# Filler transposes on the tensor engine in the last batch of the self-attention and cross-attention phases

A Trainium2 kernel in raw Bass, reviewed for correctness before it was run.

## The reference

~~~python
import numpy as np
import jax
import jax.numpy as jnp
def _softmax(x, axis=-1):
    return jax.nn.softmax(x, axis=axis)
def _gelu(x):
    return jax.nn.gelu(x, approximate=True)
def _silu(x):
    return jax.nn.silu(x)
def _sigmoid(x):
    return jax.nn.sigmoid(x)
def _layernorm(x, axis=-1, eps=1e-05):
    m = jnp.mean(x, axis=axis, keepdims=True)
    v = jnp.var(x, axis=axis, keepdims=True)
    return (x - m) / jnp.sqrt(v + eps)
def _scatter_add(tgt, idx, src, axis=0):
    return tgt.at[idx].add(src)
def _segment_sum(src, seg, n):
    return jax.ops.segment_sum(src, seg, n)
kernel_name = 'mk_pixart_seq_d1_seqx_r2_87c654'
def setup_inputs(seed: int=0):
    np.random.seed(seed)
    _w = jnp.asarray
    def _rec_inputs():
        import jax
        import jax.numpy as jnp
        _rk = jax.random.key(seed)
        x = -0.0002928 + 1 * jax.random.normal(jax.random.fold_in(_rk, 1), (16, 224, 512), jnp.float32)
        _lenS = 224 - jax.random.randint(jax.random.fold_in(_rk, 7), (16,), 0, max(1, 224 // 4) + 1, jnp.int32)
        _lenS2 = 750 - jax.random.randint(jax.random.fold_in(_rk, 8), (16,), 0, max(1, 750 // 4) + 1, jnp.int32)
        cond_1024 = 0.0061147 + 1.02565 * jax.random.normal(jax.random.fold_in(_rk, 11), (16, 512), jnp.float32)
        _ctx_1024P = jax.random.normal(jax.random.fold_in(_rk, 12), (16, 16, 512), jnp.float32)
        _ctx_1024c = jax.random.dirichlet(jax.random.fold_in(_rk, 512), 0.3 * jnp.ones((16,), jnp.float32), (16, 750))
        _ctx_1024t = jnp.einsum('bsk,bkd->bsd', _ctx_1024c, _ctx_1024P)
        _ctx_1024t = _ctx_1024t * jax.lax.rsqrt(jnp.mean(jnp.square(_ctx_1024t)) + 1e-12) * 0.953939
        ctx_1024 = -0.00265004 + 0.998804 * (_ctx_1024t + 0.3 * jax.random.normal(jax.random.fold_in(_rk, 612), (16, 750, 512), jnp.float32))
        return (x, cond_1024, ctx_1024)
    x, cond_1024, ctx_1024 = _rec_inputs()
    def _L0_xcond_setup():
        import jax, jax.numpy as jnp
        import numpy as np
        LN_EPS = 1e-06
        def _ln(x):
            mu = jnp.mean(x, axis=-1, keepdims=True)
            var = jnp.var(x, axis=-1, keepdims=True)
            return (x - mu) * jax.lax.rsqrt(var + LN_EPS)
        key = jax.random.key(seed)
        H, NH = (512, 16)
        B, N, S = (4, 512, 77)
        MLP = int(H * 4.0)
        ks = jax.random.split(key, 20)
        s = 1.0 / np.sqrt(H)
        return {'x': jax.random.normal(ks[0], (B, N, H), jnp.float32), 'c': jax.random.normal(ks[1], (B, H), jnp.float32), 'context': jax.random.normal(ks[2], (B, S, H), jnp.float32), 'W_mod': jax.random.normal(ks[3], (H, 6 * H), jnp.float32) * s, 'b_mod': jnp.zeros((6 * H,), jnp.float32), 'W_qkv': jax.random.normal(ks[4], (H, 3 * H), jnp.float32) * s, 'b_qkv': jnp.zeros((3 * H,), jnp.float32), 'W_proj': jax.random.normal(ks[5], (H, H), jnp.float32) * s, 'b_proj': jnp.zeros((H,), jnp.float32), 'W_qc': jax.random.normal(ks[6], (H, H), jnp.float32) * s, 'b_qc': jnp.zeros((H,), jnp.float32), 'W_kvc': jax.random.normal(ks[7], (H, 2 * H), jnp.float32) * s, 'b_kvc': jnp.zeros((2 * H,), jnp.float32), 'W_cproj': jax.random.normal(ks[8], (H, H), jnp.float32) * s, 'b_cproj': jnp.zeros((H,), jnp.float32), 'W_mlp1': jax.random.normal(ks[9], (H, MLP), jnp.float32) * s, 'b_mlp1': jnp.zeros((MLP,), jnp.float32), 'W_mlp2': jax.random.normal(ks[10], (MLP, H), jnp.float32) * (1.0 / np.sqrt(MLP)), 'b_mlp2': jnp.zeros((H,), jnp.float32)}
    _L0_xcond_all = _L0_xcond_setup()
    _L0_xcond_in = {k: v for k, v in _L0_xcond_all.items() if k in ('W_mod', 'b_mod', 'W_qkv', 'b_qkv', 'W_proj', 'b_proj', 'W_qc', 'b_qc', 'W_kvc', 'b_kvc', 'W_cproj', 'b_cproj', 'W_mlp1', 'b_mlp1', 'W_mlp2', 'b_mlp2')}
    del _L0_xcond_all
    return {'x': x, 'cond_1024': cond_1024, 'ctx_1024': ctx_1024, 'L0_xcond_W_mod': _L0_xcond_in['W_mod'], 'L0_xcond_b_mod': _L0_xcond_in['b_mod'], 'L0_xcond_W_qkv': _L0_xcond_in['W_qkv'], 'L0_xcond_b_qkv': _L0_xcond_in['b_qkv'], 'L0_xcond_W_proj': _L0_xcond_in['W_proj'], 'L0_xcond_b_proj': _L0_xcond_in['b_proj'], 'L0_xcond_W_qc': _L0_xcond_in['W_qc'], 'L0_xcond_b_qc': _L0_xcond_in['b_qc'], 'L0_xcond_W_kvc': _L0_xcond_in['W_kvc'], 'L0_xcond_b_kvc': _L0_xcond_in['b_kvc'], 'L0_xcond_W_cproj': _L0_xcond_in['W_cproj'], 'L0_xcond_b_cproj': _L0_xcond_in['b_cproj'], 'L0_xcond_W_mlp1': _L0_xcond_in['W_mlp1'], 'L0_xcond_b_mlp1': _L0_xcond_in['b_mlp1'], 'L0_xcond_W_mlp2': _L0_xcond_in['W_mlp2'], 'L0_xcond_b_mlp2': _L0_xcond_in['b_mlp2']}
def reference(x, cond_1024, ctx_1024, L0_xcond_W_mod, L0_xcond_b_mod, L0_xcond_W_qkv, L0_xcond_b_qkv, L0_xcond_W_proj, L0_xcond_b_proj, L0_xcond_W_qc, L0_xcond_b_qc, L0_xcond_W_kvc, L0_xcond_b_kvc, L0_xcond_W_cproj, L0_xcond_b_cproj, L0_xcond_W_mlp1, L0_xcond_b_mlp1, L0_xcond_W_mlp2, L0_xcond_b_mlp2):
    import jax
    import jax.numpy as jnp
    def _L0_xcond_ref(x, c, context, W_mod, b_mod, W_qkv, b_qkv, W_proj, b_proj, W_qc, b_qc, W_kvc, b_kvc, W_cproj, b_cproj, W_mlp1, b_mlp1, W_mlp2, b_mlp2):
        import jax, jax.numpy as jnp
        import numpy as np
        LN_EPS = 1e-06
        def _ln(x):
            mu = jnp.mean(x, axis=-1, keepdims=True)
            var = jnp.var(x, axis=-1, keepdims=True)
            return (x - mu) * jax.lax.rsqrt(var + LN_EPS)
        B, N, H = x.shape
        NH = 16
        hd = H // NH
        scale = hd ** (-0.5)
        c_proj = jax.nn.silu(c) @ W_mod + b_mod
        shift_a, scale_a, gate_a, shift_m, scale_m, gate_m = jnp.split(c_proj, 6, axis=-1)
        def modulate(t, shift, sc):
            return t * (1 + sc[:, None]) + shift[:, None]
        x_norm = modulate(_ln(x), shift_a, scale_a)
        qkv = x_norm @ W_qkv + b_qkv
        q, k, v = jnp.split(qkv, 3, axis=-1)
        q = q.reshape(B, N, NH, hd).transpose(0, 2, 1, 3)
        k = k.reshape(B, N, NH, hd).transpose(0, 2, 1, 3)
        v = v.reshape(B, N, NH, hd).transpose(0, 2, 1, 3)
        attn_w = jax.nn.softmax(jnp.einsum('bhqd,bhkd->bhqk', q, k) * scale, axis=-1)
        attn_out = jnp.einsum('bhqk,bhkd->bhqd', attn_w, v)
        attn_out = attn_out.transpose(0, 2, 1, 3).reshape(B, N, H)
        attn_out = attn_out @ W_proj + b_proj
        x = x + gate_a[:, None] * attn_out
        S = context.shape[1]
        q_c = _ln(x) @ W_qc + b_qc
        kv_c = _ln(context) @ W_kvc + b_kvc
        k_c, v_c = jnp.split(kv_c, 2, axis=-1)
        q_c = q_c.reshape(B, N, NH, hd).transpose(0, 2, 1, 3)
        k_c = k_c.reshape(B, S, NH, hd).transpose(0, 2, 1, 3)
        v_c = v_c.reshape(B, S, NH, hd).transpose(0, 2, 1, 3)
        c_attn_w = jax.nn.softmax(jnp.einsum('bhqd,bhsd->bhqs', q_c, k_c) * scale, axis=-1)
        c_attn_out = jnp.einsum('bhqs,bhsd->bhqd', c_attn_w, v_c)
        c_attn_out = c_attn_out.transpose(0, 2, 1, 3).reshape(B, N, H)
        c_attn_out = c_attn_out @ W_cproj + b_cproj
        x = x + c_attn_out
        x_norm2 = modulate(_ln(x), shift_m, scale_m)
        h = jax.nn.gelu(x_norm2 @ W_mlp1 + b_mlp1)
        h = h @ W_mlp2 + b_mlp2
        x = x + gate_m[:, None] * h
        return x
    x = _L0_xcond_ref(x, cond_1024, ctx_1024, L0_xcond_W_mod, L0_xcond_b_mod, L0_xcond_W_qkv, L0_xcond_b_qkv, L0_xcond_W_proj, L0_xcond_b_proj, L0_xcond_W_qc, L0_xcond_b_qc, L0_xcond_W_kvc, L0_xcond_b_kvc, L0_xcond_W_cproj, L0_xcond_b_cproj, L0_xcond_W_mlp1, L0_xcond_b_mlp1, L0_xcond_W_mlp2, L0_xcond_b_mlp2)
    return x
_drawn_inputs = setup_inputs
def setup_inputs(seed=0):
    import zlib
    import numpy as np
    out = dict(_drawn_inputs(seed))
    spreads = {'L0_xcond_b_mod': (0.0, 0.1),
     'L0_xcond_b_qkv': (0.0, 0.1),
     'L0_xcond_b_proj': (0.0, 0.1),
     'L0_xcond_b_qc': (0.0, 0.571),
     'L0_xcond_b_kvc': (0.0, 0.1),
     'L0_xcond_b_cproj': (0.0, 0.1),
     'L0_xcond_b_mlp1': (0.0, 0.1),
     'L0_xcond_b_mlp2': (0.0, 0.1)}
    factors = {}
    for name, (base, spread) in spreads.items():
        noise = np.random.default_rng([zlib.crc32(name.encode()), seed]).standard_normal(out[name].shape)
        drawn = base * np.exp(spread * noise) if base else spread * noise
        out[name] = jnp.asarray(drawn.astype(out[name].dtype))
    for name, factor in factors.items():
        out[name] = (out[name] * factor).astype(out[name].dtype)
    return out
~~~

## The kernel before

This version passed the check below.

Parts that the change does not touch are left out, as marked.

~~~python
from contextlib import ExitStack
import concourse.bass as bass
from concourse import mybir
ALU = mybir.AluOpType
ACT = mybir.ActivationFunctionType
F32 = mybir.dt.float32
F32R = mybir.dt.float32r
AX_X = mybir.AxisListType.X
P = 128
B, N, H = 16, 224, 512
S = 750
NH, HD = 16, 32
MLP = 4 * H
KC = H // P
HPG = P // HD
QT, QN = 2, N // 2
ST, SN = 6, S // 6
SHALF = (4 * SN, 2 * SN)
CROWS = 112
TERMS = 3
SCALE = float(HD) ** -0.5
EPS = 1e-6
GT = 4
GN = GT * P
GR = 3
SHIFT_A, SCALE_A, GATE_A, SHIFT_M, SCALE_M, GATE_M = range(6)
class Batch:
    def __init__(self, c, i=0):
        self.c, self.i = c, i
        self.par = c % 2
    def plus(self, d):
        return Batch(self.c + d, self.i)
    def index(self):
        return self.i * 2 + self.c
    def n(self, per, k):
        return self.i * (2 * per) + (self.c * per + k)
    def pair(self, per, k=0):
        return self.i * per + ((self.c // 2) * per + k)
def wait(eng, sem, value):
    if not (isinstance(value, int) and value <= 0):
        eng.wait_ge(sem, value)
def product(pe, out, lhs, rhs, first, last):
    pe.matmul(out, lhs[0], rhs[1], start=first, stop=False)
    pe.matmul(out, lhs[1], rhs[0], start=False, stop=False)
    return pe.matmul(out, lhs[0], rhs[0], start=False, stop=last)
def keep_warm(pe, bank, ident, count):
    for _ in range(count):
        pe.transpose(bank[:, 0:P], ident[:], ident[:])
def alloc(nc, ctx, phase):
    def sb(name, shape, dt=F32):
        return ctx.enter_context(nc.sbuf_tensor(f"{phase}_{name}", shape, dt))
    def ps(name, shape=(P, 512)):
        return ctx.enter_context(nc.psum_tensor(f"{phase}_{name}", list(shape), F32))
    sems = []
    def sem(name):
        sems.append(nc.alloc_semaphore(f"{phase}_{name}"))
        return sems[-1]
    def clear():
        nc.clear_and_free_semaphores(sems)
        nc.all_engine_barrier()
    ctx.callback(clear)
    return sb, ps, sem
class Room:
    def __init__(self, nc, phase, at, end):
        self.nc, self.phase, self.at, self.end = nc, phase, at, end
    def take(self, name, shape, dt=F32):
        words = 1
        for n in shape[1:]:
            words *= n
        at, self.at = self.at, self.at + (4 * words + 31) // 32 * 32
        assert self.at <= self.end
        return self.nc.alloc_sbuf_tensor_at(f"{self.phase}_{name}", list(shape), dt, offset=at)
class Seam:
    def __init__(self, sem, bkv):
        self.bkv, self.bkv_in = bkv, sem("bkv_in")
        self.cT_ps, self.cT_h, self.cT_l = sem("cT_ps"), sem("cT_h"), sem("cT_l")
        self.k_ps, self.k_h, self.k_l = sem("k_ps"), sem("k_h"), sem("k_l")
        self.v_ps, self.v_done = sem("v_ps"), sem("v_done")
        self.k_stacked, self.q_stacked = ([sem(f"{x}_stacked{g}") for g in range(2)] for x in "kq")
        self.c_loaded = [sem(f"c_loaded{half}") for half in range(2)]
        self.x1_out, self.qc_out = sem("x1_out"), sem("qc_out")
        self.ones_set = sem("ones_set")
def load_tiles(eng, c_in, src, t0, t1, done):
    for p0, p1 in ((0, CROWS), (CROWS, SN)):
# ... lines 85 to 98 left out
SBUF_END = 224 * 1024
KHALVES = ((0, 376), (376, S - 376))
def self_phase(nc, x, cond_t, w_mod, b_mod, w_qkv, b_qkv_t, w_proj, b_proj, w_qc, b_qc_t, gates, x1, qc, mod_t,
               context, w_kvc, b_kvc_t, wqkv, wqkv_raw, wkv, wkv_raw, c_in, seam, ident, neg_half, eps):
    with ExitStack() as ctx:
        sb, ps, sem = alloc(nc, ctx, "self")
# ... lines 105 to 115 left out
        ROWS = TERMS * HD + 2
# ... lines 117 to 166 left out
        sc_ps = [ps(f"sc_ps{i}") for i in range(2)]
        st_ps = [ps(f"st_ps{i}") for i in range(2)]
        pj_ps = [ps(f"pj_ps{i}") for i in range(2)]
        tx_ps = ps("tx_ps")
        or_ps = ps("or_ps")
        R0 = 256
# ... lines 173 to 203 left out
        MOD = (SHIFT_A, SCALE_A, GATE_A, GATE_M, SHIFT_M, SCALE_M)
        mod_raw = [w[:, i] for w in (wm, wm_gates, wm_mlp) for i in range(2)]
        MOD_BANK = (sc_ps[0], sc_ps[1], or_ps, pj_ps[1], pj_ps[0], pj_ps[1])
        FIRST_TX = (tx_ps, or_ps)
        CHUNKS = [(wqkv_raw[:, k, at:at + H], wqkv[0][:, k, at:at + H], wqkv[1][:, k, at:at + H], f)
# ... lines 209 to 211 left out
        WEIGHTS = {"k": 0, "q": KC, "v": 2 * KC, "p": 3 * KC, "c": 4 * KC}
        STACK = 16 * HPG * TERMS
        LAG = 6
        block = ctx.enter_context(nc.Block())
        FILL = [[("c", 1, 1), ("k", 0, 0)], [("k", 0, 1)], [("k", 1, 0)], [("k", 1, 1)],
# ... lines 217 to 219 left out
        END = {B - 2: [[("c", 1, 1, B - 5), ("k", 0, 0, B - 1)], [("k", 0, 1, B - 1)], [("k", 1, 0, B - 1)], [("k", 1, 1, B - 1)],
# ... lines 221 to 231 left out
        STATS_AT = ({4: (0, 1, 2), 5: (3, 4, 5)}, {NH + 3: range(ST)})
        INVERSE_AT, MEAN_AT = (6, NH + 5), (7, NH + 7)
        NORMAL_AT = ({7: (0,), 8: (1,), 9: (2,), 10: (3,), 11: (4, 5)}, {NH + 11: (0, 1, 2), NH + 12: (3, 4, 5)})
        TILES_AT = {12: (0,), 13: (1,), 14: (2, 3), 15: (4, 5)}
        WKV_AT = (9, 10, 11, 12, 14, 15, NH, NH + 1)
        V_AT = {15: 0, NH: 1, NH + 1: 2, NH + 2: 3, NH + 3: 4, NH + 4: 5}
        K_AT = {NH + 5: 0, NH + 7: 1, NH + 8: 2, NH + 12: 3, NH + 13: 4, NH + 14: 5, NH + 15: 6}
        KEEP_K_AT = {NH + 6: 0, NH + 9: 1, NH + 10: 2, NH + 12: 3, NH + 13: 4, NH + 14: 5, NH + 15: 6}
# ... lines 240 to 253 left out
        USERS = [[(kind, o.c) for b in range(-1, B + 1) for h in range(NH) for kind, c, part, o in fills(Batch(b), h, "kqvpc")
                  if c == bank and part == 0] + [("c", B - 1)] for bank in range(2)]
        def bank_free(kind, c, o):
            i = USERS[c].index((kind, o.c))
# ... lines 258 to 266 left out
        def tile_bank(o, t):
            return (st_ps + sc_ps)[t % 4] if o else pj_ps[t % 2]
        def tile_bank_free(o, t):
            if o == 0:
# ... lines 271 to 280 left out
        HIGH_O = {1: 1, 5: 2, 8: 3}
        LOW_O = {2: 1, 6: 2, 9: 3}
# ... lines 283 to 425 left out
        def _(pe):
            def trans(src, c, ready, b, done, bank=tx_ps):
                pe.wait_ge(ready, b.n(2, 2))
                for k in range(2):
                    for t in range(QT):
                        at = k * N + t * QN
                        last = pe.transpose(bank[:, at:at + QN], src[:, t, (2 * c + k) * P:(2 * c + k + 1) * P], ident[0:QN, 0:QN])
                last.then_inc(done, 1)
            def weights_ready(kind, c, part, o, k):
# ... lines 435 to 466 left out
            def turn_maxima(b, g, old):
# ... lines 468 to 476 left out
                else:
                    pe.wait_ge(m_row, b.n(KC, g))
                pe.transpose(tx_ps[0:HPG * QT, 0:QN], nmax[:, g % 2].rearrange("p j t -> p (j t)"), ident[0:QN, 0:QN]).then_inc(m_ps, 1)
            def score_t(b, h):
                g, j = h // HPG, h % HPG
# ... lines 482 to 488 left out
                for kt in range(QT):
                    last = pe.matmul(st_ps[h % 2][0:QN, kt * N:(kt + 1) * N], kst[:, b.par, j, g, kt * QN:(kt + 1) * QN],
                                     qst[:, b.par, g, j, :], start=True, stop=True)
                last.then_inc(turned, 1)
# ... lines 493 to 549 left out
            def turn_context(o, t):
                pe.wait_ge(chat_c, o * ST + t + 1)
                pe.wait_ge(*tile_bank_free(o, t))
                for k in range(KC):
                    last = pe.transpose(tile_bank(o, t)[:, k * SN:(k + 1) * SN], c_in[:, t, k * P:(k + 1) * P], ident[0:SN, 0:SN])
                last.then_inc(seam.cT_ps, 1)
            def cross_v(t):
# ... lines 557 to 562 left out
                                   tuple(w[:, k, H:2 * H] for w in wkv), k == 0, k == KC - 1)
                last.then_inc(seam.v_ps, 1)
            def cross_k(i):
                g, (c0, cn) = i // 2, KHALVES[i % 2]
                pe.wait_ge(*k_bank_free(i))
                pe.wait_ge(seam.cT_l, ST)
                if i == 0:
                    pe.wait_ge(wkv_l, 2 * KC)
                for k in range(KC):
                    last = product(pe, k_bank(i)[:, 0:cn], tuple(w[:, k, g * P:(g + 1) * P] for w in wkv),
                                   tuple(c[:, k, c0:c0 + cn] for c in seam.cT), k == 0, k == KC - 1)
                last.then_inc(seam.k_ps, 1)
            def modulation_rows(i):
                for k in range(KC):
                    if i < 2 and k % 2 == 0:
                        pe.wait_ge(first_in[i][k // 2], 16)
                    elif k == 0:
                        pe.wait_ge(wm_in[i - 2], 16)
                    last = pe.matmul(MOD_BANK[i][0:B, :], silu[:, k], mod_raw[i][:, k], start=k == 0, stop=k == KC - 1)
                last.then_inc(mod_ps, 1)
            def turn_rows(bank, src, done):
                for n in range(2):
                    for k in range(KC):
                        at = (n * KC + k) * B
                        last = pe.transpose(bank[:, at:at + B], src(n, k), ident[0:B, 0:B])
                last.then_inc(done, 1)
            def body(b, att, nxt, prv, old):
                for h in range(NH):
                    for o, l in late(b, h, att, prv):
                        score_t(o, l)
                    work = fills(b, h, "kqvpc")
                    for f in work[0:1]:
                        fill(b, *f)
                    if h % HPG == HPG - 1 and att:
                        turn_maxima(b, h // HPG, old)
                    if h < NH - 1 and att:
                        score(b, h + 1)
                    if h == NH - 1 and nxt:
                        score(b.plus(1), 0)
                    for f in work[1:]:
                        fill(b, *f)
                    if seam_step(b, h) in V_AT:
                        cross_v(V_AT[seam_step(b, h)])
                    if seam_step(b, h) in K_AT:
                        cross_k(K_AT[seam_step(b, h)])
                    if b.c == 1 and h in (13, 14):
                        pe.wait_ge(proj_done, h - 12)
                        modulation_rows(h - 9)
                    for o, g in late_group(b, h, att, prv):
                        pv(o, g)
                        sums(o, g)
                    for _, c, _, o in fills(b, h, ("tx",)):
                        turn_x(b, c, o)
                    for t in TILES_AT.get(seam_step(b, h), ()):
                        turn_context(0, t)
                    for _, c, _, o in fills(b, h, ("ty",)):
                        turn_y(b, c, o, att)
                    if b.c == 0 and h == NH - 1:
                        pe.wait_ge(v_done, Batch(1).n(2, 2))
                        modulation_rows(3)
                    if b.c == 1 and h == 15:
                        pe.wait_ge(mlp_rows, 2)
                        turn_rows(pj_ps[1], lambda n, k: wm_mlp[0:B, n, 0, k * P:(k + 1) * P], mod_turned)
            pe.wait_ge(silu_done, 1)
            modulation_rows(0)
            pe.wait_ge(shaped, 1)
            trans(x_in, 0, xhat1, Batch(0), xT_ps, FIRST_TX[0])
            modulation_rows(1)
            trans(x_in, 1, xhat1, Batch(0), xT_ps, FIRST_TX[1])
            pe.wait_ge(bm_in, 16)
            turn_rows(st_ps[1], lambda n, k: bm[:, (SHIFT_M + n) * H + k * P:(SHIFT_M + n) * H + (k + 1) * P], bm_turned)
            pe.wait_ge(mod_rows, 2)
            turn_rows(st_ps[0], lambda n, k: vt[0:B, 0, n, k * P:(k + 1) * P], mod_turned)
            keep_warm(pe, pj_ps[0], ident, 16)
            start = Batch(-1)
            for h in range(NH):
                for f in fills(start, h, "kqvpc"):
                    fill(start, *f)
                if h in (6, 8):
                    turn_x(start, h // 2 - 3, Batch(1))
            modulation_rows(2)
            score(Batch(0), 0)
            bodies(body)
            end, last = Batch(B + 1), Batch(B - 1)
            fill(end, "c", 1, 1, last.plus(-1))
            turn_y(end, 0, last, False)
            cross_k(2 * KC - 1)
            turn_y(end, 1, last, False)
            for t in range(4):
                turn_context(1, t)
            fill(end, "c", 0, 0, last)
            turn_context(1, 4)
            fill(end, "c", 0, 1, last)
            turn_context(1, 5)
            fill(end, "c", 1, 0, last)
            fill(end, "c", 1, 1, last)
        @block.vector
        def _(dve):
            def stats(b, src, ready, value, st, mv, s_stats, s_mv):
                for t in range(QT):
                    wait(dve, ready, value(t))
                    last = dve.bn_stats(st[:, t], src[:, t])
                last.then_inc(s_stats, 1)
                dve.wait_ge(s_stats, b.n(1, 1))
                dve.memset(turn[:], 0.0)
                for t in range(QT):
                    last = dve.bn_aggr(mv[:, t], st[:, t])
                last.then_inc(s_mv, 1)
            def neg_mean(b, mv, rs, nm, s_rstd, s_nmr):
                dve.wait_ge(s_rstd, b.n(1, 1))
                dve.scalar_tensor_tensor(out=nm[:], in0=mv[:, :, 0], scalar=-1.0, in1=rs[:], op0=ALU.mult, op1=ALU.mult).then_inc(s_nmr, 1)
            def modulate(b, c):
                bank = FIRST_TX[c] if b.c == 0 else tx_ps
                if c == 0:
                    wait(dve, xT_l, b.n(2, 0))
                dve.wait_ge(xT_ps, b.n(2, c + 1))
                for k in range(2):
                    m = 2 * c + k
                    last = dve.tensor_scalar(xv[:, m], bank[:, k * N:(k + 1) * N], mod_t[:, KC + m, b.c:b.c + 1],
                                             mod_t[:, m, b.c:b.c + 1], ALU.mult, ALU.add)
                last.then_inc(xT_v, 1)
            def lows(b, c, high, low, bias, first_chunk, dst):
                dve.wait_ge(high, b.n(2, c + 1))
                for m in range(2):
                    last = dve.scalar_tensor_tensor(out=dst[1][:, 2 * c + m], in0=pj_ps[c][:, m * N:(m + 1) * N],
                                                    scalar=bias[:, first_chunk + m:first_chunk + m + 1],
                                                    in1=dst[0][:, 2 * c + m].bitcast(F32), op0=ALU.add, op1=ALU.subtract)
                last.then_inc(low, 1)
            def add_bias(b, t):
                dve.wait_ge(proj_ps, b.n(2, t + 1))
                wait(dve, x1_out, b.n(32, 0))
                if b.c == 0:
# ... lines 695 to 700 left out
            def low_y(b, c):
                dve.wait_ge(yT_h, b.n(2, c + 1))
                dve.tensor_tensor(yT[1][:, 2 * c:2 * c + 2], tx_ps[:, 0:2 * N].rearrange("p (m n) -> p m n", m=2),
                                  yT[0][:, 2 * c:2 * c + 2].bitcast(F32), ALU.subtract).then_inc(yT_l, 1)
            def low_wkv(i):
# ... lines 706 to 739 left out
            def split_maxima(b, g):
                turned = tx_ps[0:HPG * QT, 0:QN]
                dve.wait_ge(m_ps, b.n(KC, g + 1))
                wait(dve, m_in, b.n(32 * KC, 32 * g))
# ... lines 744 to 762 left out
            def body(b, att, nxt, prv, old):
                z, y2, far_b = b.plus(-1), b.plus(-2), b.plus(2)
                for h in range(NH):
# ... lines 766 to 808 left out
                    if seam_step(b, h) in WKV_AT:
                        low_wkv(WKV_AT.index(seam_step(b, h)))
                    for t in TILES_AT.get(seam_step(b, h), ()):
                        low_context(0, t)
                    for o in range(2):
                        for t in STATS_AT[o].get(seam_step(b, h), ()):
                            stats_context(o, t)
                        if seam_step(b, h) == max(STATS_AT[o]):
# ... lines 817 to 835 left out
            def keep_first_modulation():
                dve.wait_ge(mod_turned, 1)
                dve.tensor_copy(mod_t[:, 0:2 * KC], st_ps[0][:, 0:2 * KC * B].rearrange("p (m b) -> p m b", b=B)).then_inc(mod_done, 1)
                dve.wait_ge(mod_done, 1)
            def columns(bank):
                return bank[:, 0:2 * KC * B].rearrange("p (m b) -> p m b", b=B)
            def keep_bias():
                dve.wait_ge(bm_turned, 1)
                dve.tensor_copy(bm_t[:, 0:KC], columns(st_ps[1])[:, 0:KC])
                dve.tensor_scalar(bm_t[:, KC:2 * KC], columns(st_ps[1])[:, KC:2 * KC], 1.0, None, ALU.add).then_inc(bm_kept, 1)
            def keep_modulation():
                dve.wait_ge(mod_turned, 2)
# ... lines 848 to 907 left out
        def _(act):
# ... lines 909 to 958 left out
            def exps(b, h):
# ... lines 960 to 962 left out
                wait(act, pv_done, b.n(KC, g if j else g - 1))
                act.activation(prT[:, slot(h)], st_ps[h % 2][0:QN, 0:QT * N].rearrange("p (k t) -> p k t", k=QT), ACT.Exp).then_inc(exped, 1)
            def high_o(b, g):
                if g == 0:
# ... lines 967 to 969 left out
            def highs_y(b, c):
                wait(act, c_ps, b.n(2, 0))
                act.wait_ge(yT_ps, b.n(2, c + 1))
                act.copy(yT[0][:, 2 * c:2 * c + 2], tx_ps[:, 0:2 * N].rearrange("p (m n) -> p m n", m=2)).then_inc(yT_h, 1)
            def evict(kind, c, part, o):
                if kind == "k" and part == 1:
# ... lines 976 to 995 left out
            def body(b, att, nxt, prv, old):
                z, y2 = b.plus(-1), b.plus(-2)
                for h in range(NH):
# ... lines 999 to 1022 left out
                    if seam_step(b, h) == 1:
                        load_context(0)
                    for t in NORMAL_AT[0].get(seam_step(b, h), ()):
                        normalize_context(0, t)
                    for t in TILES_AT.get(seam_step(b, h), ()):
                        high_context(0, t)
                    if seam_step(b, h) + 1 in WKV_AT:
# ... lines 1030 to 1032 left out
                    if seam_step(b, h) in V_AT:
                        keep_v(V_AT[seam_step(b, h)])
                    for t in NORMAL_AT[1].get(seam_step(b, h), ()):
                        normalize_context(1, t)
            def high_w(i):
# ... lines 1038 to 1072 left out
        def _(pool):
# ... lines 1074 to 1107 left out
            def body(b, att, nxt, prv, old):
                a, z, y2, far_b = b.plus(1), b.plus(-1), b.plus(-2), b.plus(2)
                for h in range(NH):
# ... lines 1111 to 1136 left out
                    if b.c == B and h == 13:
                        rstd(z, mv2, ve2, rs2, mvs2, vareps2, rstd2)
                        pool.wait_ge(rstd2, z.n(1, 1))
            pool.memset(ident[:], 0.0)
            pool.memset(neg_half[:], -0.5)
            pool.memset(eps[:], EPS).then_inc(filled, 1)
            pool.memset(ones[:], 1.0).then_inc(constant, 1)
            pool.wait_ge(filled, 1)
            pool.affine_select(out=ident[:], in_=ident[:], compare_op=ALU.not_equal, fill=1.0, base=0,
                               pattern=[[-1, P]], channel_multiplier=1).then_inc(shaped, 1)
            pool.wait_ge(shaped, 1)
# ... lines 1148 to 1160 left out
EARLY_PIECES = 12
BANKS = ("sc0", "sc1", "sc2", "even", "tr0", "tr1", "odd", "or")
# ... lines 1163 to 1208 left out
def cross_phase(nc, ctx_in_dram, qc, o_dram, wkv, c_in, seam, pieces, ident, neg_half, eps, sems, banks, lead):
    sem = lambda name: sems(f"cross_{name}")
    ROWS = TERMS * HD + 2
# ... lines 1212 to 1237 left out
    *sc_ps, even_ps, tr0_ps, tr1_ps, odd_ps, or_ps = banks
    tr_ps = (tr0_ps, tr1_ps)
    R0 = 256
    w_in = lead.w_in
# ... lines 1242 to 1251 left out
    maxed, m_least, m_ps, m_h, m_row, m_in = (sem(s) for s in ("maxed", "m_least", "m_ps", "m_h", "m_row", "m_in"))
    st_ps, exped, pre_summed, p_summed, constant = (sem(s) for s in ("st_ps", "exped", "pre_summed", "p_summed", "constant"))
    pv_done, inverted = lead.pv_done, lead.inverted
    sum_ps, o_done, o_out = lead.sum_ps, lead.o_done, lead.o_out
    STACK, QSTACK = 16 * HPG * TERMS, 16 * TERMS
    UNITS = (((0, 0, SHALF[0], 0),), ((1, 0, SHALF[0], 0),), ((0, SHALF[0], SHALF[1], 0), (1, SHALF[0], SHALF[1], SHALF[1])))
    FILL = [[("k", 0, 0)], [("k", 0, 1)], [("k", 1, 0)], [("k", 1, 1)], [("k", 2, 0)], [("k", 2, 1)], [], [("v", 0)],
            [("k", 3, 0)], [("v", 1)], [("k", 3, 1), ("c", 0), ("c", 1)], [("v", 2), ("c", 2)], [("v", 3)], [("v", 4), ("c", 3)],
            [("c", 4)], [("v", 5), ("c", 5)]]
    PV_EARLY, TILE_EARLY = (6, 14), (("c", 0), ("c", 4))
    ORDER = [f for step in FILL for f in step]
    LAG = 6
    def last_step(b, h):
        return (b.c - (B - 1)) * NH + h
    CPROJ_AT = {11: 0, 12: 1, 13: 2, 14: 3}
    HIGH_O_AT, LOW_O_AT = {8: (2,), 9: (3,), 10: (0, 1)}, {8: (2,), 9: (3,), 10: (0, 1)}
    O_ORDER = (2, 3, 0, 1)
    HIGH_AT = {6: (0, 1), 7: (2, 3), 11: (4, 5), 12: (6, 7), 13: (8, 9), 14: (10, 11)}
    LOW_AT = {7: (0, 1), 8: (2, 3), 12: (4, 5), 13: (6, 7), 14: (8, 9), 15: (10, 11)}
    BIAS_X_AT = {11: (0, 1), 12: (2, 3)}
    RESIDUAL_AT, INVERSE_AT, MEAN_AT, NORM_AT = ({at + t: t for t in range(GT)} for at in (12, 12, 13, 13))
    TURN_X_AT = {NH - 1: (0, 1), NH: (2,), NH + 1: (3,)}
    MODULATE_AT = {NH + t: t for t in range(GT)}
    SPLIT_X_AT = NH + 5
# ... lines 1276 to 1283 left out
    OF = {"k": 1, "v": 1, "c": 2}
# ... lines 1285 to 1292 left out
    TURN_BANK = (0, 1, 1, 1)
    STATS_AT = (1, 2, 4, 6, 7, 9)
    def latest(b, parity, count):
        mine = [(b.plus(-1), f) for f in ORDER[parity::2] if b.c > 0 and exists(b.plus(-1), f[0])]
        mine += [(b, f) for f in ORDER[:count][parity::2] if exists(b, f[0])]
        return evicted(*mine[-1]) if mine else (v_done, ST)
    def bank_free(b, fill):
# ... lines 1300 to 1313 left out
    def here(b):
        return b.plus(-2)
    def bank(h, c):
        return tr_ps[(h + c) % 2]
    def late(b, h, att, prv):
        if h >= LAG:
# ... lines 1320 to 1343 left out
    MID_PARTS, END_PARTS = {}, {}
# ... lines 1345 to 1351 left out
    def sync(sp):
# ... lines 1353 to 1357 left out
        def load_q(b, g):
            wait(sp, st_ps, b.n(3 * NH, 3 * HPG * (g + 1) - 3 * NH))
            if b.c == B - 1 and g == 0:
                sp.wait_ge(seam.qc_out, 32 * B)
# ... lines 1362 to 1364 left out
        def stack_k(b, g, heads=range(HPG)):
            sp.wait_ge(k_l, b.n(2 * KC, 2 * g + 2))
            wait(sp, st_ps, b.n(3 * NH, 3 * HPG * (g + 1) - 3 * NH))
            for j in heads:
                for r, s in enumerate((0, 1, 0)):
# ... lines 1370 to 1387 left out
        def load_first_x():
            sp.wait_ge(st_ps, 3 * (NH * (B - 1) + HPG))
            for t in range(GT):
                sp.dma_start(lead.x2[:, t], lead.x1[t * P:(t + 1) * P]).then_inc(lead.first_x[t], 16)
# ... lines 1392 to 1426 left out
    def tensor(pe):
        def fill_(body_b, fill, halves=(0, 1)):
# ... lines 1429 to 1433 left out
            if kind == "c":
                t, = where
                wait(pe, chat, here(b).n(ST, t + 1))
                for k in range(KC):
                    last = pe.transpose(place(body_b, fill)[:, k * SN:(k + 1) * SN], c_in[:, t, k * P:(k + 1) * P], ident[0:SN, 0:SN])
                last.then_inc(cT_ps, 1)
            if kind == "k":
# ... lines 1441 to 1458 left out
        def turn_maxima(b, g):
            pe.wait_ge(m_least, b.n(KC, g + 1))
            wait(pe, m_row, b.n(KC, g))
            pe.wait_ge(*turn_bank_free(b, g))
            pe.transpose(turn_bank(b, g)[0:HPG * QT, 0:QN], nmax[:, g % 2], ident[0:QN, 0:QN]).then_inc(m_ps, 1)
        def score(b, h, u):
            g, j = h // HPG, h % HPG
# ... lines 1466 to 1475 left out
        def score_t(b, h, c):
# ... lines 1477 to 1482 left out
            for m in range(2):
                kt = 2 * c + m
                last = pe.matmul(bank(h, c)[0:SN, m * N:(m + 1) * N], kst[g][j][:, kt * SN:(kt + 1) * SN],
                                 qst[g][:, j, :], start=True, stop=True)
            last.then_inc(st_ps, 1)
        def pv(b, g):
            pe.wait_ge(exped, b.n(3 * NH, 3 * HPG * (g + 1)))
# ... lines 1490 to 1527 left out
            if 0 in halves and t == 0:
                pe.wait_ge(v_done, ST * B)
                pe.wait_ge(w_l, KC)
            if 0 in halves and t == 1:
                pe.wait_ge(m_row, KC * (B - 1) + 3)
            if 0 in halves and t > 1:
                pe.wait_ge(lead.x2_done, t - 1)
            for i, k in [(i, k) for i, k in enumerate(O_ORDER) if i // 2 in halves]:
                if t == 0:
                    pe.wait_ge(lead.oT_l, i + 1)
                last = product(pe, (even_ps, odd_ps)[t % 2][:], tuple(v[:, k, t * P:(t + 1) * P] for v in lead.oT),
                               tuple(w[:, k] for w in lead.wcp), i == 0, i == KC - 1)
            if 1 in halves:
                last.then_inc(lead.cp_ps, 1)
        def first_trans(t):
            if t == 0:
                pe.wait_ge(maxed, NH * 3 * B)
            pe.wait_ge(lead.xhat, t + 1)
            for k in range(KC):
                last = pe.transpose(lead.turned[t][:, k * P:(k + 1) * P], lead.x2[:, GT + t, k * P:(k + 1) * P], ident[:])
            last.then_inc(lead.xT_ps, 1)
        def body(b, att, nxt, prv):
            a = b.plus(1)
            for h in range(NH):
                step = last_step(b, h)
                cproj_due, steady = CPROJ_AT.get(step), step < 0
                for o, l in late(b, h, att, prv):
                    score_t(o, l, 0)
                for o, g in late_group(b, h, att, prv) if h in PV_EARLY and steady else ():
                    pv(o, g)
                for f, o in fill_at(b, h, "c") if h in PV_EARLY else ():
                    fill_(o, f)
                for f, o in fill_at(b, h, "kv"):
                    fill_(o, f, (0,))
                if cproj_due is not None:
                    first_cproj(cproj_due, (0,))
                for o, l in late(b, h, att, prv):
                    score_t(o, l, 1)
                if h < NH - 1 and att:
                    score(b, h + 1, 0)
                if h == NH - 1 and nxt:
                    score(a, 0, 0)
                for f, o in fill_at(b, h, "kv"):
                    fill_(o, f, (1,))
                if cproj_due is not None:
                    first_cproj(cproj_due, (1,))
                if step in MID_PARTS:
                    product_parts(*MID_PARTS[step])
                if h % HPG == HPG - 1 and att:
                    turn_maxima(b, h // HPG)
                for o, l in late(b, h, att, prv):
                    score_t(o, l, 2)
                for u in (1, 2):
                    if h < NH - 1 and att:
                        score(b, h + 1, u)
                    if h == NH - 1 and nxt:
                        score(a, 0, u)
                for f, o in fill_at(b, h, "c") if h not in PV_EARLY else ():
                    if f in TILE_EARLY:
                        fill_(o, f)
                for o, g in late_group(b, h, att, prv) if h not in PV_EARLY and steady else ():
                    pv(o, g)
                    sums(o, g)
                for o, g in late_group(b, h - 1, att, prv) if h - 1 in PV_EARLY and steady else ():
                    sums(o, g)
                if step in END_PARTS:
                    product_parts(*END_PARTS[step])
                for f, o in fill_at(b, h, "c") if h not in PV_EARLY else ():
                    if f not in TILE_EARLY:
                        fill_(o, f)
                for t in TURN_X_AT.get(last_step(b, h), ()):
                    first_trans(t)
        for u in range(3):
            score(Batch(0), 0, u)
        bodies(pe, body)
    def vector(dve):
        def stats(b, t):
            if b.c == 2:
                dve.wait_ge(seam.c_loaded[t // 3], 96)
            else:
                dve.wait_ge(c_loaded[t], here(b).n(32, 0))
            dve.bn_stats(st[:, t], c_in[:, t]).then_inc(stats_done, 1)
        def aggregate(b, half):
            at = range(3 * half, 3 * half + 3)
            dve.wait_ge(stats_done, here(b).n(ST, 3 * half + 3))
            dve.memset(turn[:], 0.0)
# ... lines 1614 to 1691 left out
        def body(b, att, nxt, prv):
            a = b.plus(1)
            for h in range(NH):
# ... lines 1695 to 1716 left out
                for o, g in divided(b, h, att, prv, 2) if step < 24 else ():
                    invert(o, g)
                for g in LOW_O_AT.get(step, ()):
                    first_low_o(g)
                if step in MODULATE_AT:
# ... lines 1722 to 1734 left out
    def scalar(act):
# ... lines 1736 to 1781 left out
        def exps(b, h, c):
            act.wait_ge(st_ps, b.n(3 * NH, 3 * h + c + 1))
            if b.c == 0 and h == 0 and c == 0:
                act.wait_ge(seam.x1_out, 32 * B)
            if c == 0 and not last_slot(b, h):
# ... lines 1787 to 1790 left out
                else:
                    wait(act, p_summed, b.n(NH, h - (HPG if j else 2 * HPG) + 1))
                    wait(act, pv_done, b.n(KC, read))
            act.activation(probabilities(b, h)[:, 2 * c:2 * c + 2], bank(h, c)[0:SN, 0:2 * N].rearrange("p (k t) -> p k t", k=2),
                           ACT.Exp).then_inc(exped, 1)
        def body(b, att, nxt, prv):
            for h in range(NH):
# ... lines 1798 to 1808 left out
                step = last_step(b, h)
                for i in HIGH_AT.get(step, ()):
                    high_piece(i)
                for g in HIGH_O_AT.get(step, ()):
                    first_high_o(g)
                if step in NORM_AT:
# ... lines 1815 to 1821 left out
    def gpsimd(pool):
# ... lines 1823 to 1844 left out
        def stack_last_k(heads):
            pool.wait_ge(k_l, 2 * KC * B)
            pool.wait_ge(st_ps, 3 * NH * (B - 1))
            for j in heads:
                for r, s in enumerate((0, 1, 0)):
# ... lines 1850 to 1861 left out
        def body(b, att, nxt, prv):
            for h in range(NH):
# ... lines 1864 to 1871 left out
                if step == 5:
                    stack_last_k(range(2, HPG))
                for t in BIAS_X_AT.get(step, ()):
                    first_bias_x(t)
                for i in LOW_AT.get(step, ()):
                    low_piece(i)
                if step in INVERSE_AT:
# ... lines 1879 to 1884 left out
def mlp_phase(nc, x1, o_dram, pieces, w1, b_mlp1_t, w_mlp2, b_mlp2, seam, low_at, gates, out, ident, neg_half, eps, sems, banks, lead):
    MC = MLP // P
    TILES = B * N // P
    GROUPS = TILES // GT
    LAG = 2
# ... lines 1890 to 1910 left out
    LAST_AT = 256
# ... lines 1912 to 1934 left out
    SPLIT_AT = {4: 0, 7: 1, 9: 2, 11: 3}
    RESIDUAL_AT = {5: 0, 8: 1, 10: 2, 12: 3}
    NORM_AT = {6: 0, 9: 1, 11: 2, 13: 3}
    TURN_AT = {7: 0, 10: 1, 12: 2, 14: 3}
    def ahead(n, c, at):
        return GT * (n + 1) + at[c] if n + 1 < GROUPS and c in at else None
    def w2_chunks(n, c):
        return {0: (), 1: range(4)}.get(c, range(2 * c, min(2 * c + 2, MC))) if n == 0 else ()
    LATE_PIECES = {2: 0, 3: 2, 4: 4, 5: 6}
    def late_pieces(n, c):
# ... lines 1945 to 2004 left out
    def tensor(pe):
# ... lines 2006 to 2011 left out
        def trans_x(u):
# ... lines 2013 to 2016 left out
            for k in range(KC):
                last = pe.transpose(t_ps[:, k * P:(k + 1) * P], x_in[:, k * P:(k + 1) * P], ident[:])
            last.then_inc(xT_ps, 1)
        def hidden(q):
# ... lines 2021 to 2258 left out
def build(nc, x, context, cond_t, w_mod, b_mod, w_qkv, b_qkv_t, w_proj, b_proj, w_qc, b_qc_t, w_kvc, b_kvc_t,
          w_cproj, b_cproj, w_mlp1, b_mlp1_t, w_mlp2, b_mlp2, out):
    x1 = nc.dram_tensor("x1", (B, N, H), F32, kind="Internal").ap()
    qc = nc.dram_tensor("qc", (B, 2, H, N), F32, kind="Internal").ap()
    o_cross = nc.dram_tensor("o_cross", (H, B, N), F32, kind="Internal").ap()
    gates = nc.dram_tensor("gates", (2, B, H), F32, kind="Internal").ap()
    with ExitStack() as ctx:
        sb, ps, sem = alloc(nc, ctx, "shared")
        ident = sb("ident", [P, P])
        neg_half, eps = sb("neg_half", [P, 8]), sb("eps", [P, 8])
        mod_t = sb("mod_t", [P, 4 * KC, B])
        seam = Seam(sem, sb("bkv", [P, 2 * KC]))
        def place(name, size):
            at = nc.sbuf_base
            ctx.enter_context(nc.sbuf_tensor(name, [P, size], F32))
# ... lines 2274 to 2286 left out
        self_phase(nc, x, cond_t, w_mod, b_mod, w_qkv, b_qkv_t, w_proj, b_proj, w_qc, b_qc_t, gates, x1, qc, mod_t,
                   context, w_kvc, b_kvc_t, wqkv, wqkv_raw, wkv, wkv_raw, c_in, seam, ident, neg_half, eps)
        low_at = nc.sbuf_base
        places = (seam.x_at, seam.kst_at, *seam.nat_at)
# ... lines 2291 to 2296 left out
        with ExitStack() as late:
            _, ps, sems = alloc(nc, late, "late")
            banks = [ps(f"{name}_ps") for name in BANKS]
            lead = First(nc, sems, seam, low_at, wcp, mod_t[:, 2 * KC:4 * KC], banks, len(pieces), x1, b_kvc_t[:, KC:2 * KC], b_cproj, b_mlp1_t)
            cross = cross_phase(nc, context, qc, o_cross, wkv, c_in, seam, pieces, ident, neg_half, eps, sems, banks, lead)
            mlp = mlp_phase(nc, x1, o_cross, pieces, w1, b_mlp1_t, w_mlp2, b_mlp2, seam, low_at, gates, out, ident, neg_half, eps,
                            sems, banks, lead)
            block = late.enter_context(nc.Block())
# ... lines 2305 to 2309 left out
def kernel(x, cond_1024, ctx_1024, **weights):
# ... lines 2311 to 2325 left out
    aps = {name[3:]: nc.dram_tensor(name, a.shape, F32, kind="ExternalInput").ap() for name, a in arrays.items()}
    out = nc.dram_tensor("out", (B, N, H), F32, kind="ExternalOutput").ap()
# ... lines 2328 to 2331 left out
~~~

## The change

The tensor engine idles in the last batch of each attention phase, where no next batch is left to project, and its clock falls back to the slow rate. The change adds `stay_busy`, a run of small identity transposes, at the points where the engine would otherwise wait. The transposes write columns 448 to 511 of `st_ps[0]`, `tr_ps[0]` or `tx_ps`. The turned scores end at column 448, so no result is touched and no semaphore count changes.

~~~diff
--- before.py
+++ after.py
@@ -45,8 +45,11 @@
     return pe.matmul(out, lhs[0], rhs[0], start=False, stop=last)
 def keep_warm(pe, bank, ident, count):
     for _ in range(count):
         pe.transpose(bank[:, 0:P], ident[:], ident[:])
+def stay_busy(pe, bank, ident, count):
+    for _ in range(count):
+        pe.transpose(bank[:, 448:512], ident[0:64, :], ident[0:64, 0:64])
 def alloc(nc, ctx, phase):
     def sb(name, shape, dt=F32):
         return ctx.enter_context(nc.sbuf_tensor(f"{phase}_{name}", shape, dt))
     def ps(name, shape=(P, 512)):
@@ -594,8 +597,10 @@
                     for f in work[0:1]:
                         fill(b, *f)
                     if h % HPG == HPG - 1 and att:
                         turn_maxima(b, h // HPG, old)
+                    if b.c == B - 1 and h == 2:
+                        stay_busy(pe, st_ps[0], ident, 16)
                     if h < NH - 1 and att:
                         score(b, h + 1)
                     if h == NH - 1 and nxt:
                         score(b.plus(1), 0)
@@ -608,10 +613,16 @@
                     if b.c == 1 and h in (13, 14):
                         pe.wait_ge(proj_done, h - 12)
                         modulation_rows(h - 9)
                     for o, g in late_group(b, h, att, prv):
+                        if b.c == B - 1 and h == 6:
+                            stay_busy(pe, st_ps[0], ident, 16)
                         pv(o, g)
+                        if b.c == B - 1 and h == 2:
+                            stay_busy(pe, st_ps[0], ident, 18)
                         sums(o, g)
+                    if b.c == B - 1 and h == 5:
+                        stay_busy(pe, st_ps[0], ident, 10)
                     for _, c, _, o in fills(b, h, ("tx",)):
                         turn_x(b, c, o)
                     for t in TILES_AT.get(seam_step(b, h), ()):
                         turn_context(0, t)
@@ -655,8 +666,9 @@
             fill(end, "c", 0, 1, last)
             turn_context(1, 5)
             fill(end, "c", 1, 0, last)
             fill(end, "c", 1, 1, last)
+            stay_busy(pe, tx_ps, ident, 40)
         @block.vector
         def _(dve):
             def stats(b, src, ready, value, st, mv, s_stats, s_mv):
                 for t in range(QT):
@@ -1559,11 +1571,13 @@
                     fill_(o, f)
                 for f, o in fill_at(b, h, "kv"):
                     fill_(o, f, (0,))
                 if cproj_due is not None:
+                    stay_busy(pe, tr_ps[0], ident, {14: 28}.get(step, 0))
                     first_cproj(cproj_due, (0,))
                 for o, l in late(b, h, att, prv):
                     score_t(o, l, 1)
+                stay_busy(pe, tr_ps[0], ident, {5: 12}.get(step, 0))
                 if h < NH - 1 and att:
                     score(b, h + 1, 0)
                 if h == NH - 1 and nxt:
                     score(a, 0, 0)
@@ -1574,8 +1588,9 @@
                 if step in MID_PARTS:
                     product_parts(*MID_PARTS[step])
                 if h % HPG == HPG - 1 and att:
                     turn_maxima(b, h // HPG)
+                stay_busy(pe, tr_ps[0], ident, {8: 12, 9: 28}.get(step, 0))
                 for o, l in late(b, h, att, prv):
                     score_t(o, l, 2)
                 for u in (1, 2):
                     if h < NH - 1 and att:
~~~

## The check

The check is the build for the chip, then a run in the instruction-level simulator with its race detector on. The run must end, and the outputs must be finite and agree with the reference within bounds. The ways it can end:

A. it passes
B. a data race: two accesses to the same memory (SBUF, PSUM or DRAM) that nothing orders, a PSUM bank conflict among them
C. a semaphore race: a wait that different increments can meet, or an increment or clear that is not ordered with a wait and can change what the wait sees
D. deadlock or hang: instructions wait on each other for ever, whether the build finds the cycle, the simulator stops, or the run times out
E. NaN or inf turns up in an output or on the way
F. wrong values: finite, but they differ from the reference by more than the check allows
G. a read of memory that was never written or still holds another tile's data, or an access out of bounds
H. the build refuses the kernel: no space, an operand or instruction that the hardware rules do not allow, or a check of the builder such as low-precision accumulation
I. the chip stops the program with an error

## The review, before the run

**Shapes and dtypes.** `pe.transpose(bank[:, 448:512], ident[0:64, :], ident[0:64, 0:64])` turns a [64, 128] input into [128, 64] with a 64x64 identity, all fp32. `turn_context` already has the same form with `ident[0:SN, 0:SN]`. Safe.

**Semaphores.** `stay_busy` increments nothing and waits on nothing, so all counts stay as they were. No cycle can form.

**Data.** The self phase's `score_t` writes columns 0 to 2*224 = 448 of `st_ps`, and the cross phase's writes `m * N:(m + 1) * N`, again up to 448. Columns 448 to 511 hold no score. `turn_context(1, t)` later fills columns 0 to 500 of `st_ps[0]`, but it runs after the filler on the same in-order engine. Values are unchanged.

**Accumulation bits.** A transpose may clear the bank's written bits. Each turned-score matmul is its own group (`start=True, stop=True`), so no open group in these banks is lost.

**`ident`.** The tensor engine waited on `shaped` long before. Safe.

**`tx_ps`, 40 transposes at the end.** The last `turn_y` is followed by `c` fills that need both `yT` halves. `low_y` must therefore have finished reading `tx_ps`. Safe, provided the omitted fill waits cover `yT_l`.

**`st_ps[0]` in the self phase.** Assume `late` follows `LAG = 6`, as the shown part of the cross version suggests.
- At h = 2 of batch B-1, `score_t` handles head 12 of the batch before, in `st_ps[12 % 2]` = `st_ps[0]`. Its `turned` increment releases `exps`, in which ScalarE reads `st_ps[h % 2][0:QN, 0:QT * N]`.
- The first filler, 16 transposes into `st_ps[0]`, follows in the same step. No line shown makes the tensor engine wait for `exped` of head 12 first.
- The `pv_done` wait in `exps` does not help. For j = 0 it asks only for `g - 1` groups, so head 12 need not wait for group 2's `pv`, which comes after this filler.
- The 18 transposes after `pv(o, g)` are no better placed: group 2 needs heads up to 11, not head 12.
- At h = 6, head 0 has just been written to `st_ps[0]`, and 16 transposes follow. The `pv` behind them waits for heads of the earlier batch.
- At h = 5, head 15 is in `st_ps[1]`. Reuse of that bank proves only that head 13 was read, so head 14 in `st_ps[0]` may still be under ScalarE.

**`tr_ps[0]` in the cross phase.** `bank(h, c)` is `tr_ps[(h + c) % 2]`.
- Step 5: head 15, c = 1 falls in `tr_ps[0]`, and 12 transposes follow its `score_t` at once.
- Step 8: head 2, c = 0 is in `tr_ps[0]`. The filler stands before `score_t(o, l, 2)`, the call that must wait until this bank has been read. The filler bypasses that wait.
- Step 9: head 3, c = 1 is in `tr_ps[0]`, with 28 transposes behind it.
- Step 14: head 8, c = 0 is in `tr_ps[0]`, with 28 transposes behind it.

Disjoint columns do not settle this. The Trainium skill's page "PSUM — Partial Sum Buffer" states that two engines in the same bank and 32-partition quadrant at once collide, even on disjoint columns. It asks for semaphores by bank rather than by address. The filler covers all 128 partitions, so it meets every quadrant that `exps` reads (0 to 111 or 0 to 124). It also fills the idle time in which ScalarE is emptying these banks, so real overlap is likely.

**Least trust.** The filler at h = 2 into `st_ps[0]` comes first in execution, with `exps` of head 12 unordered against it. The version passes only if the detector compares PSUM by byte address alone, or if an omitted wait covers `exps`.

A 0.25, B 0.68, C 0.01, D 0.01, E 0.01, F 0.01, G 0.01, H 0.01, I 0.01.

Forecast: B

## The result

The version failed with a data race.

~~~text
PsumBankConflict: PSUM bank conflict (core 0): Activation READ(self_st_ps0) and the earlier PE WRITE(self_st_ps0) both use PSUM bank 2, partitions 0-31, and nothing orders them: the earlier instruction is PE instruction #4924 and engine Activation is only synchronized with PE instructions through #4880. Two engines may not access one 2048-byte PSUM bank within the same 32-partition quadrant at the same time, reads included and whether or not their bytes overlap (here partitions 0-127 on PE and 0-111 on Activation): the bank is one single-ported RAM per partition and the hardware does not arbitrate. On trn2 the NEFF runs to completion and NRT reports TRAINIUM_NC_ERROR_TYPE_PSUM_COLLISION (NRT_EXEC_COMPLETED_WITH_ERR, code 1004), a colliding read can return corrupted data and a colliding Activation or DVE write is mostly dropped; measured for every pairing of a PE write, an Activation read or write and a DVE read or write in one block, clean across quadrants and across banks. Order the two with a semaphore wait, or put them on different banks. (neuron-cc's scheduler fences such pairs, in a pass concourse does not run; Tile serializes the accesses to each PSUM bank.)
Prior Instruction I-7254 :  PE Matmult out=[dt.float32@self_st_ps0_set+448:[[512, 128], [1, 64]]] in=[dt.float32@shared_ident_set:[[128, 64], [1, 64]], dt.float32@shared_ident_set:[[128, 64], [1, 128]]] start_tensor_calc=True stop_tensor_calc=True is_transpose=True tile_size=(64, 128) tile_position=(0, 0) 
Current Instruction I-12362 : ACT Activation wait:S[self_pv_done]>=58 out=[dt.float32@self_prT_set+1792:[[2240, 112], [1, 448]]] in=[dt.float32@self_st_ps0_set:[[512, 112], [1, 448]], 0, 1, 0] func=ActivationFunctionType.Exp  update:S[self_exped]++1
~~~

## The repair

A later version passed the same check. Against the failing version:

~~~diff
--- before.py
+++ after.py
@@ -593,41 +593,43 @@
                 for h in range(NH):
                     for o, l in late(b, h, att, prv):
                         score_t(o, l)
                     work = fills(b, h, "kqvpc")
                     for f in work[0:1]:
                         fill(b, *f)
                     if h % HPG == HPG - 1 and att:
                         turn_maxima(b, h // HPG, old)
                     if b.c == B - 1 and h == 2:
-                        stay_busy(pe, st_ps[0], ident, 16)
+                        pe.wait_ge(m_row, b.n(KC, 0))
+                        stay_busy(pe, tx_ps, ident, 16)
                     if h < NH - 1 and att:
                         score(b, h + 1)
                     if h == NH - 1 and nxt:
                         score(b.plus(1), 0)
                     for f in work[1:]:
                         fill(b, *f)
                     if seam_step(b, h) in V_AT:
                         cross_v(V_AT[seam_step(b, h)])
                     if seam_step(b, h) in K_AT:
                         cross_k(K_AT[seam_step(b, h)])
                     if b.c == 1 and h in (13, 14):
                         pe.wait_ge(proj_done, h - 12)
                         modulation_rows(h - 9)
                     for o, g in late_group(b, h, att, prv):
                         if b.c == B - 1 and h == 6:
-                            stay_busy(pe, st_ps[0], ident, 16)
+                            stay_busy(pe, pj_ps[1], ident, 16)
                         pv(o, g)
                         if b.c == B - 1 and h == 2:
-                            stay_busy(pe, st_ps[0], ident, 18)
+                            stay_busy(pe, tx_ps, ident, 18)
                         sums(o, g)
                     if b.c == B - 1 and h == 5:
-                        stay_busy(pe, st_ps[0], ident, 10)
+                        pe.wait_ge(c_l, Batch(B - 4).n(2, 2))
+                        stay_busy(pe, pj_ps[1], ident, 10)
                     for _, c, _, o in fills(b, h, ("tx",)):
                         turn_x(b, c, o)
                     for t in TILES_AT.get(seam_step(b, h), ()):
                         turn_context(0, t)
                     for _, c, _, o in fills(b, h, ("ty",)):
                         turn_y(b, c, o, att)
                     if b.c == 0 and h == NH - 1:
                         pe.wait_ge(v_done, Batch(1).n(2, 2))
                         modulation_rows(3)
@@ -1566,36 +1568,42 @@
                 for o, l in late(b, h, att, prv):
                     score_t(o, l, 0)
                 for o, g in late_group(b, h, att, prv) if h in PV_EARLY and steady else ():
                     pv(o, g)
                 for f, o in fill_at(b, h, "c") if h in PV_EARLY else ():
                     fill_(o, f)
                 for f, o in fill_at(b, h, "kv"):
                     fill_(o, f, (0,))
                 if cproj_due is not None:
-                    stay_busy(pe, tr_ps[0], ident, {14: 28}.get(step, 0))
+                    if step == 14:
+                        pe.wait_ge(maxed, b.n(NH * 3, (NH - 1) * 3 - 2))
+                        stay_busy(pe, sc_ps[0], ident, 28)
                     first_cproj(cproj_due, (0,))
                 for o, l in late(b, h, att, prv):
                     score_t(o, l, 1)
-                stay_busy(pe, tr_ps[0], ident, {5: 12}.get(step, 0))
+                if step == 5:
+                    pe.wait_ge(*turn_bank_free(b, 1))
+                    stay_busy(pe, odd_ps, ident, 12)
                 if h < NH - 1 and att:
                     score(b, h + 1, 0)
                 if h == NH - 1 and nxt:
                     score(a, 0, 0)
                 for f, o in fill_at(b, h, "kv"):
                     fill_(o, f, (1,))
                 if cproj_due is not None:
                     first_cproj(cproj_due, (1,))
                 if step in MID_PARTS:
                     product_parts(*MID_PARTS[step])
                 if h % HPG == HPG - 1 and att:
                     turn_maxima(b, h // HPG)
-                stay_busy(pe, tr_ps[0], ident, {8: 12, 9: 28}.get(step, 0))
+                if step in (8, 9):
+                    pe.wait_ge(m_row, b.n(KC, 2))
+                    stay_busy(pe, odd_ps, ident, {8: 12, 9: 28}[step])
                 for o, l in late(b, h, att, prv):
                     score_t(o, l, 2)
                 for u in (1, 2):
                     if h < NH - 1 and att:
                         score(b, h + 1, u)
                     if h == NH - 1 and nxt:
                         score(a, 0, u)
                 for f, o in fill_at(b, h, "c") if h not in PV_EARLY else ():
                     if f in TILE_EARLY:
~~~

## Which parts matter

Each of these was run through the same check:

- the repair without its part at lines 1575 to 1575 (from `stay_busy(pe, tr_ps[0], ident, {14: 28}.get(step, 0))`) of the failing version: failed with a data race ("PsumBankConflict: PSUM bank conflict (core 0): Activation READ(late_tr0_ps) and the earlier PE WRITE(late_tr0_ps) both use PSUM bank 4, partitions 0-31, and nothing orders them: the earlier instruction is PE instruction #12869 and engine Activation is only synchronized with PE instructions through #12849. Two engines may not access one 2048-byte PSUM bank within the same 32-partition quadrant at the same time, reads included and whether or not their bytes overlap (here partitions 0-127 on PE and 0-124 on Activation): the bank is one single-ported RAM per")
- the repair without its part at lines 1579 to 1579 (from `stay_busy(pe, tr_ps[0], ident, {5: 12}.get(step, 0))`) of the failing version: failed with a data race ("PsumBankConflict: PSUM bank conflict (core 0): Activation READ(late_tr0_ps) and the earlier PE WRITE(late_tr0_ps) both use PSUM bank 4, partitions 0-31, and nothing orders them: the earlier instruction is PE instruction #12587 and engine Activation is only synchronized with PE instructions through #12575. Two engines may not access one 2048-byte PSUM bank within the same 32-partition quadrant at the same time, reads included and whether or not their bytes overlap (here partitions 0-127 on PE and 0-124 on Activation): the bank is one single-ported RAM per")
- the repair without its part at lines 1592 to 1592 (from `stay_busy(pe, tr_ps[0], ident, {8: 12, 9: 28}.get(step, 0))`) of the failing version: failed with a data race ("PsumBankConflict: PSUM bank conflict (core 0): Activation READ(late_tr0_ps) and the earlier PE WRITE(late_tr0_ps) both use PSUM bank 4, partitions 0-31, and nothing orders them: the earlier instruction is PE instruction #12679 and engine Activation is only synchronized with PE instructions through #12664. Two engines may not access one 2048-byte PSUM bank within the same 32-partition quadrant at the same time, reads included and whether or not their bytes overlap (here partitions 0-127 on PE and 0-124 on Activation): the bank is one single-ported RAM per")
- only the part of the repair at lines 602 to 602 (from `stay_busy(pe, st_ps[0], ident, 16)`) of the failing version: failed with a data race, as before
- only the part of the repair at lines 618 to 624 (from `stay_busy(pe, st_ps[0], ident, 16)`) of the failing version: failed with a data race, as before
- only the part of the repair at lines 1575 to 1575 (from `stay_busy(pe, tr_ps[0], ident, {14: 28}.get(step, 0))`) of the failing version: failed with a data race, as before

## Why

**The fault.** `stay_busy(pe, st_ps[0], ident, 16)` and its companions in `st_ps[0]` and `tr_ps[0]` have the tensor engine write columns 448 to 511 of banks whose columns 0 to 447 ScalarE may still have to read. The columns are disjoint, but the bank is shared. `stay_busy` waits on nothing.

**How the message arises.** The ScalarE instruction is the `exps` read `st_ps[h % 2][0:QN, 0:QT * N]`, 448 columns on 112 partitions. The PE instruction is a filler, since it writes `self_st_ps0_set+448`, 64 columns wide.

The ScalarE wait is `S[self_pv_done]>=58`. With `b.n(KC, ...)` and KC = 4, 58 = 14·4 + 2, so it belongs to batch 14. A count of 2 comes from `g if j else g - 1` with head 12 (g = 3, j = 0) or with heads 9 to 11 (g = 2). Only heads 10 and 12 use `st_ps[0]`.

Head 12 fits. If `late` follows `LAG = 6`, head 12's `score_t` runs at h = 2 of batch 15, just ahead of the first filler. Head 10's read should already be over before head 12 overwrites the bank, though the lines with that wait are not printed.

The order is then: `score_t` fills `st_ps[0]` and increments `turned`; ScalarE may start; PE goes on to the fillers. Nothing makes PE wait for `exped` of head 12 before these fillers, and nothing makes ScalarE wait for the fillers. The tool says ScalarE is synchronized with PE only through #4880, while the filler is #4924. The `pv_done` wait covers only two groups of batch 14.

**The cross phase has the same fault.** `bank(h, c)` is `tr_ps[(h + c) % 2]`, so the fillers at steps 5, 8, 9 and 14 go into `tr_ps[0]` while that bank may hold one of a head's three score parts that ScalarE has not yet read.

**The repair.** It moves every filler but the final one to another bank and adds waits that appear to stand for that bank's last reader:
- At h = 2, both fillers go to `tx_ps`, behind `pe.wait_ge(m_row, b.n(KC, 0))`.
- At h = 5 and 6 they go to `pj_ps[1]`, behind `pe.wait_ge(c_l, Batch(B - 4).n(2, 2))` at h = 5.
- At steps 5, 8 and 9 they go to `odd_ps`, behind `turn_bank_free(b, 1)` or `m_row`.
- At step 14 they go to `sc_ps[0]`, behind `maxed` reaching 15·48 + 43 = 763. Of batch 15 that is three units for each of heads 0 to 13 and one unit of head 14.

As far as the printed lines show, this is a cure: the fillers now come after waits on the new bank's reader. Nothing in it hides the conflict from the checker. The final `stay_busy(pe, tx_ps, ident, 40)` and the helper itself are unchanged in the passing version, so neither that call nor the form of the helper had to change.

**What the runs decide.** Leaving out any one of the three cross-phase parts (lines 1575, 1579, 1592) fails on `late_tr0_ps`, so each is needed. Line 602 alone, lines 618 to 624 alone and line 1575 alone each still fail. At least one self-phase part is needed, since the first failure is on `self_st_ps0`.

**Not settled.** The repair without line 602, or without lines 618 to 624, was not run, so neither is shown necessary by itself. The runs do not separate the three fillers inside lines 618 to 624, nor step 8 from step 9. Whether #4924 belongs to the 16 or the 18 fillers at h = 2 is not shown. Nor is it shown whether every added wait is needed.

## On a chip

It would do harm wherever the two accesses overlap in time. The Trainium skill's page "PSUM — Partial Sum Buffer" reports that a TensorE write against a ScalarE read in one bank and quadrant raises `PSUM_COLLISION`, disjoint columns included, with status 1004 and mostly wrong data in the colliding read. No chip run of this kernel is shown, so how often the fillers would meet the read is not known.

## The review in hindsight

The review forecast B and named the pair that the tool's message fits: the fillers into `st_ps[0]` against the `exps` read of head 12. The deciding step was to refuse the disjoint-column argument and look for a wait on the bank's reader: "No line shown makes the tensor engine wait for `exped` of head 12 first."

Its reading of `pv_done` was also right. It said that for j = 0 the wait "asks only for `g - 1` groups", and the 58 in the message is 14·4 + 2.

It worked out four cross-phase places with `(h + c) % 2`. Steps 5 and 14 were each confirmed by a run that left out that part of the repair; steps 8 and 9 share one part, so the run without it confirms at least one of the two. Its verdict on the final `tx_ps` filler held too, as the passing version keeps that line.

The separate claims about the fillers at h = 5, h = 6 and after `pv` fit the printed lines, but no run isolates them.

## What to carry to other kernels

When work is added to an engine only to keep it busy, treat each target PSUM bank as a real write: find every access to that bank by another engine, before and after the new write, and the wait that orders each with it. Unused columns in a bank give no protection, because the conflict is per bank and 32-partition quadrant. Check every inserted site by itself; here each of the three cross-phase parts, left unrepaired, was enough to fail the check.
